# A change to a kernel

A Trainium2 kernel in Tile for eight cores. Each change is traced through the code before it is run; then its result is given, and at the end why.

## The reference

~~~python
import numpy as np
import jax
import jax.numpy as jnp
def _softmax(x, axis=-1):
    return jax.nn.softmax(x, axis=axis)
def _gelu(x):
    return jax.nn.gelu(x, approximate=True)
def _silu(x):
    return jax.nn.silu(x)
def _sigmoid(x):
    return jax.nn.sigmoid(x)
def _layernorm(x, axis=-1, eps=1e-05):
    m = jnp.mean(x, axis=axis, keepdims=True)
    v = jnp.var(x, axis=axis, keepdims=True)
    return (x - m) / jnp.sqrt(v + eps)
def _scatter_add(tgt, idx, src, axis=0):
    return tgt.at[idx].add(src)
def _segment_sum(src, seg, n):
    return jax.ops.segment_sum(src, seg, n)
kernel_name = 'mk_sandwich_d1_jaxref_r4_2d3a0d'
def setup_float32(seed: int=0):
    np.random.seed(seed)
    _w = jnp.asarray
    def _L0_attn_setup():
        import jax, jax.numpy as jnp
        import numpy as np
        D_MODEL = 512
        NHEAD = 16
        HEAD_DIM = D_MODEL // NHEAD
        B, L = (4, 1024)
        LN_EPS = 1e-05
        def _decay_lambda(beta):
            tiny = jnp.finfo(jnp.float32).tiny
            return jnp.clip(1.0 - jnp.power(2.0, -beta), tiny, 1.0 - 1e-09)
        def _retention_scan(v, lam):
            v_t = jnp.moveaxis(v, 1, 0)
            lam_b = lam[None, :, None]
            def step(state, vt):
                state = lam_b * state + vt
                return (state, state)
            init = jnp.zeros_like(v_t[0])
            _, out = jax.lax.scan(step, init, v_t)
            return jnp.moveaxis(out, 0, 1)
        def _layernorm(y, gamma, beta):
            mu = jnp.mean(y, axis=-1, keepdims=True)
            var = jnp.mean(jnp.square(y - mu), axis=-1, keepdims=True)
            return (y - mu) * jax.lax.rsqrt(var + LN_EPS) * gamma + beta
        key = jax.random.key(0)
        ks = jax.random.split(key, 8)
        s = 1.0 / np.sqrt(D_MODEL)
        x = jax.random.normal(ks[0], (B, L, D_MODEL), dtype=jnp.float32)
        Wq = jax.random.uniform(ks[1], (D_MODEL, D_MODEL), jnp.float32, -s, s)
        Wv = jax.random.uniform(ks[2], (D_MODEL, D_MODEL), jnp.float32, -s, s)
        Wo = jax.random.uniform(ks[3], (D_MODEL, D_MODEL), jnp.float32, -s, s)
        Wg = jax.random.uniform(ks[4], (D_MODEL, D_MODEL), jnp.float32, -s, s)
        ln_gamma = jnp.ones((D_MODEL,), jnp.float32)
        ln_beta = jnp.zeros((D_MODEL,), jnp.float32)
        beta = 5.0 + 1.0 * (jnp.arange(NHEAD, dtype=jnp.float32) / float(NHEAD))
        return {'x': x, 'Wq': Wq, 'Wv': Wv, 'Wo': Wo, 'Wg': Wg, 'ln_gamma': ln_gamma, 'ln_beta': ln_beta, 'beta': beta}
    _L0_attn_in = _L0_attn_setup()
    def _L0_ffn_setup():
        import jax, jax.numpy as jnp
        import numpy as np
        B, S, H, I = (1, 64, 512, 1536)
        def _quantized_matmul(x, w, scale):
            wq = w.astype(jnp.float8_e4m3fn).astype(x.dtype)
            y = jnp.einsum('bsi,io->bso', x, wq)
            return y * scale
        key = jax.random.key(0)
        ks = jax.random.split(key, 7)
        return {'x': jax.random.normal(ks[0], (B, S, H), dtype=jnp.float32), 'gate_w': jax.random.normal(ks[1], (H, I), dtype=jnp.float32) * 0.02, 'up_w': jax.random.normal(ks[2], (H, I), dtype=jnp.float32) * 0.02, 'down_w': jax.random.normal(ks[3], (I, H), dtype=jnp.float32) * 0.02, 'gate_scale': jax.random.uniform(ks[4], (I,), dtype=jnp.float32, minval=0.5, maxval=1.5), 'up_scale': jax.random.uniform(ks[5], (I,), dtype=jnp.float32, minval=0.5, maxval=1.5), 'down_scale': jax.random.uniform(ks[6], (H,), dtype=jnp.float32, minval=0.5, maxval=1.5)}
    _L0_ffn_in = _L0_ffn_setup()
    _d = {'L0_attn_x': _L0_attn_in['x'], 'L0_attn_Wq': _L0_attn_in['Wq'], 'L0_attn_Wv': _L0_attn_in['Wv'], 'L0_attn_Wo': _L0_attn_in['Wo'], 'L0_attn_Wg': _L0_attn_in['Wg'], 'L0_attn_ln_gamma': _L0_attn_in['ln_gamma'], 'L0_attn_ln_beta': _L0_attn_in['ln_beta'], 'L0_attn_beta': _L0_attn_in['beta'], 'L0_ffn_gate_w': _L0_ffn_in['gate_w'], 'L0_ffn_up_w': _L0_ffn_in['up_w'], 'L0_ffn_down_w': _L0_ffn_in['down_w'], 'L0_ffn_gate_scale': _L0_ffn_in['gate_scale'], 'L0_ffn_up_scale': _L0_ffn_in['up_scale'], 'L0_ffn_down_scale': _L0_ffn_in['down_scale']}
    _x0 = _d['L0_attn_x']
    _d['L0_attn_x'] = jax.random.normal(jax.random.fold_in(jax.random.key(0), 1), (4, 1024, 512), dtype=_x0.dtype)
    del _x0
    return _d
def reference_float32(L0_attn_x, L0_attn_Wq, L0_attn_Wv, L0_attn_Wo, L0_attn_Wg, L0_attn_ln_gamma, L0_attn_ln_beta, L0_attn_beta, L0_ffn_gate_w, L0_ffn_up_w, L0_ffn_down_w, L0_ffn_gate_scale, L0_ffn_up_scale, L0_ffn_down_scale):
    def _L0_attn_ref(x, Wq, Wv, Wo, Wg, ln_gamma, ln_beta, beta):
        import jax, jax.numpy as jnp
        import numpy as np
        D_MODEL = 512
        NHEAD = 16
        HEAD_DIM = D_MODEL // NHEAD
        B, L = (4, 1024)
        LN_EPS = 1e-05
        def _decay_lambda(beta):
            tiny = jnp.finfo(jnp.float32).tiny
            return jnp.clip(1.0 - jnp.power(2.0, -beta), tiny, 1.0 - 1e-09)
        def _retention_scan(v, lam):
            v_t = jnp.moveaxis(v, 1, 0)
            lam_b = lam[None, :, None]
            def step(state, vt):
                state = lam_b * state + vt
                return (state, state)
            init = jnp.zeros_like(v_t[0])
            _, out = jax.lax.scan(step, init, v_t)
            return jnp.moveaxis(out, 0, 1)
        def _layernorm(y, gamma, beta):
            mu = jnp.mean(y, axis=-1, keepdims=True)
            var = jnp.mean(jnp.square(y - mu), axis=-1, keepdims=True)
            return (y - mu) * jax.lax.rsqrt(var + LN_EPS) * gamma + beta
        Bsz, Ls, D = x.shape
        lam = _decay_lambda(beta)
        q = (x @ Wq.T).reshape(Bsz, Ls, NHEAD, HEAD_DIM)
        v = (x @ Wv.T).reshape(Bsz, Ls, NHEAD, HEAD_DIM)
        ret = _retention_scan(v, lam)
        out = (q * ret).reshape(Bsz, Ls, D)
        out = _layernorm(out, ln_gamma, ln_beta)
        g = jax.nn.silu(x @ Wg.T)
        out = out * g
        return out @ Wo.T
    def _L0_ffn_ref(x, gate_w, up_w, down_w, gate_scale, up_scale, down_scale):
        import jax, jax.numpy as jnp
        import numpy as np
        B, S, H, I = (1, 64, 512, 1536)
        def _quantized_matmul(x, w, scale):
            wq = w.astype(jnp.float8_e4m3fn).astype(x.dtype)
            y = jnp.einsum('bsi,io->bso', x, wq)
            return y * scale
        gate = jax.nn.silu(_quantized_matmul(x, gate_w, gate_scale))
        up = _quantized_matmul(x, up_w, up_scale)
        fuse = gate * up
        return _quantized_matmul(fuse, down_w, down_scale)
    x = L0_attn_x
    x = x + _layernorm(_L0_attn_ref(_layernorm(x, axis=-1), L0_attn_Wq, L0_attn_Wv, L0_attn_Wo, L0_attn_Wg, L0_attn_ln_gamma, L0_attn_ln_beta, L0_attn_beta), axis=-1)
    x = x + _layernorm(_L0_ffn_ref(_layernorm(x, axis=-1), L0_ffn_gate_w, L0_ffn_up_w, L0_ffn_down_w, L0_ffn_gate_scale, L0_ffn_up_scale, L0_ffn_down_scale), axis=-1)
    return x
def setup_inputs():
    return {k: jnp.asarray(v).astype(jnp.bfloat16) for k, v in setup_float32(0).items()}
def reference(**inputs):
    out = reference_float32(**{k: v.astype(jnp.float32) for k, v in inputs.items()})
    return jax.tree.map(lambda v: v.astype(jnp.bfloat16), out)
~~~

## The kernel

This version passes the check below. Parts that the changes do not touch are left out, as marked.

~~~python
import numpy as np
from concourse import mybir
from concourse.libnrt import (
    PhysicalAddress,
    get_dma_mask_from_physical,
    logical_to_physical_core_id,
)
P = 128
D = 512
H = 16
T = 512
NT = 4
HT = 256
EPS = 1e-5
BF = mybir.dt.bfloat16
F32 = mybir.dt.float32
I32 = mybir.dt.int32
ALU = mybir.AluOpType
ACTF = mybir.ActivationFunctionType
AX = mybir.AxisListType
GROUPS = [list(range(8))]
WN = ("Wv", "Wq", "Wg", "Wo")
# ... lines 23 to 36 left out
def _target(arm, rank):
    lg = arm.logical
    phys = logical_to_physical_core_id(lg - lg % 8 + rank, arm.node_id_4, trn_type="TRN2")
    pa = PhysicalAddress.from_phys(phys, node_id=arm.node_id_4)
    return pa, get_dma_mask_from_physical(arm.pa.phys, phys)
def kernel(tc, ins, outs):
    nc = tc.nc
    V, S, G, TE = nc.vector, nc.scalar, nc.gpsimd, nc.tensor
    ET = mybir.EngineType
# ... lines 46 to 61 left out
    ):
        with tc.manual_schedule(engines={ET.Pool, ET.DVE, ET.PE, ET.Activation, ET.SP}):
            wTs = [sb.tile([P, 8, HT], BF, name=f"wT{k}") for k in range(4)]
            s0r = sb.tile([P, 4], F32, name="s0r")
            wf = [sb.tile([P, 8, 768], BF, name=f"wf{k}") for k in range(3)]
# ... lines 67 to 70 left out
            recv = [sb.tile([P, 8, D], BF, name=f"recv{j}") for j in range(NT)]
            G.memset(s0r[:], 0.0)
            own = [sb.tile([P, 2, D], BF, name=f"own{h}") for h in range(2)]
            wn = [sb.tile([P, HT], BF, name=f"wn{k}") for k in range(3)]
            wno = sb.tile([64, D], BF, name="wno")
            ids = sb.tile([P, P + 12], BF, name="ids")
            ident, qsel, expo = ids[:, 0:P], ids[:, P : P + 4], ids[:, P + 4 :].bitcast(F32)
            be16 = sb.tile([P, H], BF, name="be16")
            beta = ins["L0_attn_beta"]
            wsh = sb.tile([P, 3, 768], BF, name="wsh")
            ds_bc = sb.tile([P, HT], BF, name="ds_bc")
            rows = sb.tile([19, P], BF, name="rows")
            dgam = sb.tile([P, 4, P], BF, name="dgam")
            gb4 = sb.tile([P, D], BF, name="gb4")
            hls = [sb.tile([P, P], BF, name=f"hl{k}") for k in range(4)]
            for t in (gb4, *hls):
                G.memset(t[:], 0.0)
            def load_own(h):
                nc.sync.dma_start(
                    out=own[h][:],
                    in_=x[0, h * HT : (h + 1) * HT, :].rearrange("(j p) d -> p j d", p=P),
                )
            def load_row(k, n):
                r = ins[f"L0_{n}"][:].rearrange("(j p) -> j p", p=P)
                nc.sync.dma_start(out=rows[k : k + r.shape[0], :], in_=r)
            def load_ffn(k):
                if k < 2:
                    nc.sync.dma_start(out=wsh[:, k, :], in_=ins[f"L0_ffn_{('gate', 'up')[k]}_w"][:, :])
                else:
                    nc.sync.dma_start(
                        out=wsh[:, 2, :].rearrange("p (s f) -> p s f", s=3),
                        in_=ins["L0_ffn_down_w"][:, :].rearrange("(s p) f -> p s f", p=P),
                    )
# ... lines 104 to 116 left out
            half = sb.tile([P, 4], F32, name="half")
            V.memset(half[:], 0.5)
            mhalf = sb.tile([P, 2], F32, name="mhalf")
            V.memset(mhalf[:], -0.5)
            avg = sb.tile([P, 2], BF, name="avg")
            V.memset(avg[:, 0:1], -1.0 / D)
            V.memset(avg[:, 1:2], 1.0 / D)
            warm = sb.tile([P, D], BF, name="warm")
            V.memset(warm[:], 0.0)
            pw = pm.tile([P, D], F32, name="mm")
            for _ in range(4):
                TE.matmul(pw[:], warm[:, 0:P], warm[:], start=True, stop=True)
            xn = [sb.tile([P, 2, D], BF, name=f"xn{h}") for h in range(2)]
            xnT = [sb.tile([P, 4, HT], BF, name=f"xnT{h}") for h in range(2)]
            ret = [sb.tile([P, 4, HT], F32, name=f"ret{h}") for h in range(2)]
            p_t = [sb.tile([P, 4, HT], BF, name=f"p{h}") for h in range(2)]
            p2 = [sb.tile([P, 4, HT], BF, name="pp")] * 2
            g_t = [sb.tile([P, 4, HT], BF, name=f"g{h}") for h in range(2)]
            o_t = [sb.tile([P, 4, HT], BF, name=f"o{h}") for h in range(2)]
            tmp = [sb.tile([P, 2, D], BF, name=f"tmp{h}") for h in range(2)]
            x2 = [sb.tile([P, 2, D], BF, name=f"x2{h}") for h in range(2)]
            x2n = [sb.tile([P, 2, D], BF, name=f"x2n{h}") for h in range(2)]
            x2T = [sb.tile([P, 4, HT], BF, name=f"x2T{h}") for h in range(2)]
            fu = [sb.tile([P, 12, HT], BF, name=f"fu{h}") for h in range(2)]
            stage = [sb.tile([P, D], BF, name=f"stage{j}") for j in range(NT)]
            wt1 = [sb.tile([P, HT], BF, name=f"wt1{k}") for k in range(4)]
            vec = sb.tile([P, 19], F32, name="vec")
            def small(w, name, dt=F32):
                return wk.tile([P, w], dt, name=name)
            def power(n, src, sign):
                y = wk.tile([P, 2], F32, name="ry")
                e = half if sign > 0 else mhalf
                G.tensor_tensor(y[:, 0:n], src, e[:, 0:n], ALU.pow)
                return y
            def rsqrt_eps(n, var):
                l, y = small(2, "lnv"), small(2, "rsv")
                S.activation(l[:, 0:n], var, ACTF.Ln, bias=EPS)
                S.activation(y[:, 0:n], l[:, 0:n], ACTF.Exp, scale=-0.5)
                return y
            def wtile(k, d, m):
                return wTs[k][:, 2 * m + d // 2, (d % 2) * P : (d % 2 + 1) * P]
            def wo(m):
                return wTs[3][:, :, m * 64 : (m + 1) * 64]
# ... lines 160 to 163 left out
            ) as cc:
                sem_w, sem_s, sem_f, sem_o = cc.sems[0:4], cc.sems[4], cc.sems[5:8], cc.sems[8:]
                def gather(dst, src, sem):
                    inc = cc.remote_dma_broadcast_einops(
                        dst, src, remote_sem=sem, repeat="R p f -> S p R f"
                    )
                    cc.wait_inc(sem, inc, acquire=[dst])
                def w_transpose(k):
                    ps = pt.tile([P, 2, P], BF, name="tp")
                    for d in range(2):
                        TE.transpose(ps[:, d, :], wn[k][:, d * P : (d + 1) * P], ident)
                    S.activation(wt1[k][:], ps[:].rearrange("p a b -> p (a b)"), ACTF.Copy)
                def wo_transpose():
                    ps = pt.tile([P, 4, 64], BF, name="tp")
                    for m in range(4):
                        TE.transpose(ps[:, m, :], wno[:, m * P : (m + 1) * P], ident[0:64, 0:64])
                    S.activation(wt1[3][:], ps[:].rearrange("p m o -> p (m o)"), ACTF.Copy)
                def w_gather(k):
                    gather(wTs[k][:], wt1[k][:], sem_w[k])
                def bn(src):
                    st = small(6, "st")
                    V.bn_stats(out=st[:], in_=src)
                    return st
                def transp(ps, src, j):
                    for d in range(4):
                        TE.transpose(ps[:, d, j, :], src[:, j, d * P : (d + 1) * P], ident)
                pr = sb.tile([P, H], F32, name="pr")
                lam16 = sb.tile([P, H], F32, name="lam16")
                lnl = sb.tile([P, H], F32, name="lnl")
                lam = sb.tile([P, 4], F32, name="lam")
                wdec = sb.tile([P, NT, H], BF, name="wdec")
                mv = [wk.tile([P, 2, 2], F32, name="mv") for _ in range(2)]
                def norm(dst, src, mean, r):
                    V.tensor_scalar(dst, src, mean, r, ALU.subtract, ALU.mult)
                def aggr(h, sts):
                    for j in range(2):
                        V.bn_aggr(out=mv[h][:, j, :], in_=sts[j][:])
                    return rsqrt_eps(2, mv[h][:, :, 1])
                def norm_x(h, rs):
                    for j in range(2):
                        norm(xn[h][:, j, :], own[h][:, j, :], mv[h][:, j, 0:1], rs[:, j : j + 1])
                def x_transpose(h, a, pool=pv, name="vq"):
                    ps = pool.tile([P, 2, 2, P], BF, name=name)
                    for j in range(2):
                        for d in range(2):
                            TE.transpose(
                                ps[:, d, j, :], xn[h][:, j, (2 * a + d) * P : (2 * a + d + 1) * P], ident
                            )
                    return ps
                def x_evac(h, a, ps, on_dve=False):
                    dst, src = xnT[h][:, 2 * a : 2 * a + 2, :], ps[:].rearrange("p d j t -> p d (j t)")
                    if on_dve:
                        V.tensor_copy(dst, src)
                    else:
                        S.activation(dst, src, ACTF.Copy)
                def heat(n, w=D):
                    pw = pm.tile([P, D], F32, name="mm")
                    for _ in range(n):
                        TE.matmul(pw[:, 0:w], warm[:, 0:P], warm[:, 0:w], start=True, stop=True)
# ... lines 223 to 252 left out
                psA = pv.tile([P, 4, H], F32, name="vq")
# ... lines 254 to 259 left out
                Asb = sb.tile([P, 4, H], BF, name="Asb")
                V.tensor_copy(Asb[:], psA[:])
                x_evac(1, 0, x_transpose(1, 0, pt, "tp"))
                psS = pv.tile([P, 4, 4], F32, name="vq")
# ... lines 264 to 269 left out
                ssel = sb.tile([P, 4, 4], F32, name="ssel")
                s0w = sb.tile([P, 4], F32, name="s0w")
# ... lines 272 to 275 left out
                for arm in tc.SwitchCoreId([ET.Pool], n=256):
                    r = arm.logical % 8
                    if r % 2 == 0:
# ... lines 279 to 282 left out
                        )
                    else:
                        cc.wait_inc(sem_s, 1, acquire=[s0r[:]])
                lsel = sb.tile([P, 4, 4], F32, name="lsel")
# ... lines 287 to 291 left out
                qA = sb.tile([P, 3, 768], BF, name="qA")
                qW = [sb.tile([P, 768], BF, name=f"qW{k}") for k in range(3)]
                U16 = mybir.dt.uint16
                def quant_step(k):
                    for _ in quant_steps(k):
                        pass
                def quant_steps(k):
                    a, w = qA[:, k, :], wsh[:, k, :]
                    V.tensor_scalar(a.bitcast(U16), w.bitcast(U16), 0x7F80, None, ALU.bitwise_and)
                    yield
                    V.tensor_scalar(a, a, 2.0**-6, 24.0, ALU.max, ALU.mult)
                    yield
                scl = sb.tile([P, 3, HT], F32, name="scl")
                def scales():
                    for i in range(3):
                        S.activation(scl[:, i, :], ds_bc[:], ACTF.Copy, scale=vec[:, 12 + i : 13 + i])
                def quant_add(k):
                    G.tensor_tensor(wsh[:, k, :], wsh[:, k, :], qA[:, k, :], ALU.add)
                def quant_sub(k):
                    G.tensor_tensor(qW[k][:], wsh[:, k, :], qA[:, k, :], ALU.subtract)
                    if k == 2:
                        q3 = qW[k][:].rearrange("p (s f) -> p s f", s=3)
                        G.tensor_tensor(q3, q3, scl[:], ALU.mult)
                    gather(wf[k][:], qW[k][:], sem_f[k])
                def proj(ps, k, h, m, ds=range(4)):
                    for d in ds:
                        TE.matmul(ps, wtile(k, d, m), xnT[h][:, d, :], start=(d == 0), stop=(d == 3))
                pvq = [[None] * 4 for _ in range(2)]
                def vq(h, m, pool=pv, name="vq"):
                    pvq[h][m] = pool.tile([P, 2, HT], F32, name=name)
                    proj(pvq[h][m][:, 0, :], 0, h, m)
                    proj(pvq[h][m][:, 1, :], 1, h, m)
                both = slice(0, HT)
                tiles = [slice(j * P, (j + 1) * P) for j in range(2)]
                def scan(h, m, c=both):
                    if c.start:
                        first = ret[h][:, m, c.start - 1 : c.start]
                    else:
                        first = ret[0][:, m, HT - 1 : HT] if h else s0r[:, m : m + 1]
                    n = c.stop - c.start
                    V.tensor_tensor_scan(
                        ret[h][:, m, c], lam[:, m : m + 1].to_broadcast([P, n]), pvq[h][m][:, 0, c],
                        first, ALU.mult, ALU.add,
                    )
                def pmul(h, m, c=both):
                    V.tensor_tensor(p_t[h][:, m, c], ret[h][:, m, c], pvq[h][m][:, 1, c], ALU.mult)
                def psq(h, mm, c=both):
                    S.activation(
                        p2[h][:, 2 * mm : 2 * mm + 2, c], p_t[h][:, 2 * mm : 2 * mm + 2, c], ACTF.Square
                    )
                def gproj(h, mm, pg=None, qs=range(2)):
                    if pg is None:
                        pg = pm.tile([P, 2, HT], F32, name="mm")
                    for q in qs:
                        proj(pg[:, q, :], 2, h, 2 * mm + q)
                    return pg
                def gate(h, mm, pg):
                    S.activation(g_t[h][:, 2 * mm : 2 * mm + 2, :], pg[:], ACTF.Silu)
                def outproj(src, j, dst, ms=range(4)):
                    for m in ms:
                        TE.matmul(
                            dst.rearrange("p (r o) -> p r o", r=8), src[:, m, j * P : (j + 1) * P], wo(m),
                            start=(m == 0), stop=(m == 3),
                        )
                class A:
                    def __init__(self, h, j):
                        self.h, self.j, self.c = h, j, tiles[j]
                        self.hl = hls[2 * h + j]
                    def sums(self):
                        self.pst = pt.tile([P, 2], F32, name="tp")
                        for k, src in enumerate((p_t[self.h], p2[self.h])):
                            for m in range(4):
                                TE.matmul(
                                    self.pst[:, k : k + 1], src[:, m, self.c], avg[:, k : k + 1],
                                    start=(m == 0), stop=(m == 3),
                                )
                    def small(self):
                        nm, mu, vr, self.sv = (small(1, n) for n in ("nm", "mu", "vr", "sv1"))
                        V.tensor_copy(nm[:], self.pst[:, 0:1])
                        V.tensor_scalar(mu[:], self.pst[:, 0:1], -1.0, None, ALU.mult)
                        V.tensor_copy(self.hl[:, 0:1], self.pst[:, 0:1])
                        V.scalar_tensor_tensor(
                            vr[:], nm[:], mu[:, 0:1], self.pst[:, 1:2], ALU.mult, ALU.add
                        )
                        V.tensor_tensor(self.hl[:, 1:2], nm[:], self.hl[:, 0:1], ALU.subtract)
                        V.tensor_scalar(self.sv[:], vr[:], EPS, EPS, ALU.add, ALU.max)
                    def dev(self):
                        G.tensor_tensor(self.hl[:, 2:3], self.sv[:], half[:, 0:1], ALU.pow)
                    def rows(self):
                        psr = pt.tile([P, P], BF, name="tp")
                        TE.transpose(psr[:], self.hl[:], ident)
                        self.hlT = wk.tile([P, P], BF, name="hlT3")
                        if self.j and not self.h:
                            S.activation(self.hlT[:], psr[:], ACTF.Copy)
                        else:
                            V.tensor_copy(self.hlT[:], psr[:])
                    def gam(self):
                        pool, name = (pm, "mm") if self.h else (pv, "vq")
                        self.pM = pool.tile([P, 4, P], F32, name=name)
                        for m in range(4):
                            TE.matmul(
                                self.pM[:, m, :], dgam[:, m, :], p_t[self.h][:, m, self.c],
                                start=(m == 0), stop=False,
                            )
                    def shift(self):
                        for m in range(4):
                            TE.matmul(
                                self.pM[:, m, :], gb4[:, m * P : (m + 1) * P], self.hlT[:],
                                start=False, stop=(m == 3),
                            )
                    def gate(self, mm):
                        b = slice(2 * mm, 2 * mm + 2)
                        V.tensor_tensor(
                            o_t[self.h][:, b, self.c], self.pM[:, b, :], g_t[self.h][:, b, self.c], ALU.mult
                        )
                class Z:
                    def __init__(self, h, j, pz, sv):
                        self.h, self.j, self.pz, self.sv = h, j, pz, sv
                    def stats(self):
                        self.st = bn(self.pz[:])
                    def r1(self):
                        self.mv = small(2, "zmv")
                        V.bn_aggr(out=self.mv[:], in_=self.st[:])
                        vz = small(1, "vz")
                        V.scalar_tensor_tensor(
                            vz[:], self.sv, EPS, self.mv[:, 1:2], ALU.mult, ALU.add
                        )
                        self.rz = power(1, vz[:], -1)
                    def prep(self):
                        own_mv = mv[self.h][:, self.j, :]
                        self.mo, vo = own_mv[:, 0:1], own_mv[:, 1:2]
                        self.mo2, self.ve = small(1, "mo2"), small(1, "ve")
                        V.tensor_scalar(self.mo2[:], self.mo, 2.0, None, ALU.mult)
                        V.tensor_scalar(self.ve[:], vo, EPS, None, ALU.add)
                    def cross(self):
                        sx, self.nc = small(1, "sx"), small(1, "nc")
                        jk = w2.tile([P, D], BF, name="jk")
                        V.scalar_tensor_tensor(
                            jk[:], self.pz[:], 2.0 / D, own[self.h][:, self.j, :],
                            ALU.mult, ALU.mult, accum_out=sx[:],
                        )
                        V.scalar_tensor_tensor(
                            self.nc[:], self.mv[:, 0:1], self.mo2[:, 0:1], sx[:], ALU.mult, ALU.subtract
                        )
                    def comb(self):
                        u, v = small(1, "u"), small(1, "v")
                        self.m = small(1, "zm")
                        rz = self.rz[:, 0:1]
                        V.scalar_tensor_tensor(u[:], self.mv[:, 1:2], rz, self.nc[:], ALU.mult, ALU.subtract)
                        V.scalar_tensor_tensor(v[:], u[:], rz, self.ve[:], ALU.mult, ALU.add)
                        V.tensor_scalar(v[:], v[:], EPS, None, ALU.max)
                        self.rx = power(1, v[:], -1)
                        V.scalar_tensor_tensor(self.m[:], self.mv[:, 0:1], rz, self.mo, ALU.mult, ALU.add)
                    def add(self):
                        h, j = self.h, self.j
                        V.scalar_tensor_tensor(
                            tmp[h][:, j, :], self.pz[:], self.rz[:, 0:1], own[h][:, j, :], ALU.mult, ALU.add
                        )
                    def norm(self):
                        h, j = self.h, self.j
                        norm(x2n[h][:, j, :], tmp[h][:, j, :], self.m[:, 0:1], self.rx[:, 0:1])
                    def resid(self):
                        h, j = self.h, self.j
                        nmc = small(1, "nmc")
                        V.scalar_tensor_tensor(
                            nmc[:], self.mv[:, 0:1], -1.0, self.rz[:, 0:1], ALU.mult, ALU.mult
                        )
                        S.activation(x2[h][:, j, :], tmp[h][:, j, :], ACTF.Identity, bias=nmc[:, 0:1])
                def gate_up(h, i, pgu, c, ks=range(2), out=None):
                    for k in ks:
                        for d in range(4):
                            TE.matmul(
                                pgu[:, k, out or c],
                                wf[k][:, 2 * d + i // 6, (i % 6) * P : (i % 6 + 1) * P],
                                x2T[h][:, d, c], start=(d == 0), stop=(d == 3),
                            )
                def ffn_mm(h, i):
                    pgu = pv.tile([P, 2, HT], F32, name="vq")
                    gate_up(h, i, pgu, slice(0, HT))
                    return pgu
                def ffn(h, i, pgu=None):
                    if pgu is None:
                        pgu = ffn_mm(h, i)
                    act_mul(h, i, pgu, slice(0, HT))
                def act_mul(h, i, pgu, c):
                    mul(h, i, pgu, c, act(i, pgu, c))
                def act(i, pgu, c):
                    gt = wk.tile([P, HT], BF, name="gt")
                    S.activation(gt[:, c], pgu[:, 0, c], ACTF.Silu, scale=vec[:, i : i + 1])
                    return gt
                def mul(h, i, pgu, c, gt):
                    V.tensor_tensor(fu[h][:, i, c], pgu[:, 1, c], gt[:, c], ALU.mult)
                def pair_mm(h, i, j):
                    pgu = pv.tile([P, 2, 2, P], F32, name="vq")
                    for q in range(2):
                        gate_up(h, i + q, pgu[:, :, q, :], tiles[j], out=slice(0, P))
                    gt = wk.tile([P, 2, P], BF, name="gt2")
                    for q in range(2):
                        S.activation(
                            gt[:, q, :], pgu[:, 0, q, :], ACTF.Silu, scale=vec[:, i + q : i + q + 1]
                        )
                    return pgu, gt
                def pair_mul(h, i, j, pair):
                    pgu, gt = pair
                    V.tensor_tensor(fu[h][:, i : i + 2, tiles[j]], pgu[:, 1, :, :], gt[:], ALU.mult)
                def down(h, j, py=None, part=range(12)):
                    if py is None:
                        py = (pm if h else pt).tile([P, D], F32, name="mm" if h else "tp")
                    for i in part:
                        q, s = i // 3, i % 3
                        TE.matmul(
                            py[:].rearrange("p (h f) -> p h f", h=2),
                            fu[h][:, i, j * P : (j + 1) * P],
                            wf[2][:, 2 * q : 2 * q + 2, s * HT : (s + 1) * HT],
                            start=(i == 0), stop=(i == 11),
                        )
                    return py
                class Y:
                    def __init__(self, h, j, py=None):
                        self.h, self.j, self.py = h, j, py
                    def stats(self):
                        self.st = bn(self.py[:])
                    def r(self):
                        self.mv = small(2, "ymv")
                        V.bn_aggr(out=self.mv[:], in_=self.st[:])
                        v = small(1, "yv")
                        V.tensor_scalar(v[:], self.mv[:, 1:2], EPS, None, ALU.add)
                        self.ry = power(1, v[:], -1)
                    def fin(self):
                        h, j = self.h, self.j
                        jj = 2 * h + j
                        yn = w2.tile([P, D], BF, name="yn")
                        norm(yn[:], self.py[:], self.mv[:, 0:1], self.ry[:, 0:1])
                        V.tensor_tensor(stage[jj][:], yn[:], x2[h][:, j, :], ALU.add)
                        self.send([jj])
                    def last(self):
                        h, j = self.h, self.j
                        st = wk.tile([P, 3, 6], F32, name="st3")
                        pools = [(pt, "tp"), (pv, "vq"), (pv, "vq")] if j else [(pm, "mm"), (pm, "mm"), (pt, "tp")]
                        py = [pool.tile([P, w], F32, name=name) for (pool, name), w in zip(pools, (HT, P, P))]
# ... lines 532 to 550 left out
                    def last_norm(self):
                        h, j, py = self.h, self.j, self.py
                        nb = small(1, "nb")
                        yn = [w2.tile([P, HT], BF, name=f"yn{a}") for a in range(2)]
# ... lines 555 to 564 left out
                    def last_fin(self):
                        h, j = self.h, self.j
                        jj = 2 * h + j
                        for a in range(2):
                            V.tensor_tensor(
                                stage[jj][:, cols[a]], self.yn[a][:], x2[h][:, j, cols[a]], ALU.add
                            )
                        self.send([n for n, p in enumerate(pieces) if p[0] == jj])
# ... lines 573 to 589 left out
                def x2_transpose(h, j):
                    pool, name = [(pt, "tp"), (pv, "vq"), (pm, "mm"), (pm, "mm")][2 * h + j]
                    psx = pool.tile([P, 4, P], BF, name=name)
                    for d in range(4):
                        TE.transpose(psx[:, d, :], x2n[h][:, j, d * P : (d + 1) * P], ident)
                    c = slice(j * P, (j + 1) * P)
                    if j == 1 and h == 1:
                        V.tensor_copy(x2T[h][:, :, c], psx[:])
                    else:
                        S.activation(x2T[h][:, :, c], psx[:], ACTF.Copy)
                vq(0, 0)
                psv = pt.tile([P, 19], BF, name="tp")
                TE.transpose(psv[:], rows[:], ident[0:19, 0:19])
                quant_step(0)
                S.activation(vec[:], psv[:], ACTF.Copy)
                wo_transpose()
                S.preload_act_table_set("silu_and_others")
                quant_step(1)
                w_gather(3)
                quant_add(0)
                quant_sub(0)
                quant_add(1)
                for m in range(4):
                    S.activation(dgam[:, m, :], ident, ACTF.Copy, scale=vec[:, 15 + m : 16 + m])
                for m in range(1, 4):
                    vq(0, m)
                for m in range(4):
                    scan(0, m, tiles[0])
                    pmul(0, m, tiles[0])
                    if m % 2:
                        psq(0, m // 2, tiles[0])
                a = [A(0, j) for j in range(2)]
                z = [Z(0, j, None, None) for j in range(2)]
                pg = gproj(0, 0)
                gate(0, 0, pg)
                px = x_transpose(1, 1, pt, "tp")
                scan(0, 0, tiles[1])
                pmul(0, 0, tiles[1])
                scan(0, 1, tiles[1])
                pg = gproj(0, 1, None, (0,))
                a[0].sums()
                a[0].small()
                a[0].dev()
                quant_sub(1)
                x_evac(1, 1, px)
                gproj(0, 1, pg, (1,))
                pmul(0, 1, tiles[1])
                psq(0, 0, tiles[1])
                gate(0, 1, pg)
                scan(0, 2, tiles[1])
                pmul(0, 2, tiles[1])
                a[0].gam()
                pg = gproj(1, 0, None, (0,))
                proj(pg[:, 1, :], 2, 1, 1, range(2))
                a[0].rows()
                proj(pg[:, 1, :], 2, 1, 1, range(2, 4))
                scan(0, 3, tiles[1])
                gate(1, 0, pg)
                pmul(0, 3, tiles[1])
                psq(0, 1, tiles[1])
                a[0].shift()
                a[0].gate(0)
                a[0].gate(1)
                q2 = quant_steps(2)
                next(q2)
                pg = gproj(1, 1, None, (0,))
                z[0].sv = a[0].sv[:]
                z[0].pz = pm.tile([P, D], F32, name="mm")
                outproj(o_t[0], 0, z[0].pz[:], ms=(0, 1))
                a[1].sums()
                a[1].small()
                a[1].dev()
                outproj(o_t[0], 0, z[0].pz[:], ms=(2, 3))
                a[1].gam()
                proj(pg[:, 1, :], 2, 1, 3, range(2))
                a[1].rows()
                proj(pg[:, 1, :], 2, 1, 3, range(2, 4))
                gate(1, 1, pg)
                scales()
                z[0].prep()
                next(q2)
                z[0].stats()
                z[0].r1()
                z[0].cross()
                a[1].shift()
                vq(1, 0)
                z[0].comb()
                a[1].gate(0)
                a[1].gate(1)
                quant_add(2)
                z[0].add()
                z[0].norm()
                z[1].sv = a[1].sv[:]
                z[1].pz = pv.tile([P, D], F32, name="vq")
                vq(1, 1, pm, "mm")
                outproj(o_t[0], 1, z[1].pz[:])
                z[1].prep()
                z[1].stats()
                z[1].r1()
                pvq[1][2] = pm.tile([P, 2, HT], F32, name="mm")
                proj(pvq[1][2][:, 0, :], 0, 1, 2)
                x2_transpose(0, 0)
                z[1].cross()
                z[1].comb()
                proj(pvq[1][2][:, 1, :], 1, 1, 2)
                quant_sub(2)
                pr = [pair_mm(0, i, 0) for i in (0, 2)]
                z[1].add()
                pair_mul(0, 0, 0, pr[0])
                z[1].norm()
                pair_mul(0, 2, 0, pr[1])
                scan(1, 0)
                pr = [pair_mm(0, 4, 0)]
                x2_transpose(0, 1)
                pmul(1, 0)
                pair_mul(0, 4, 0, pr[0])
                pr = pair_mm(0, 6, 0)
                scan(1, 1)
                pair_mul(0, 6, 0, pr)
                pmul(1, 1)
                psq(1, 0)
                for i in (0, 2, 4, 6):
                    pr = pair_mm(0, i, 1)
                    if i == 2:
                        vq(1, 3, pm, "mm")
                    pair_mul(0, i, 1, pr)
                    if i == 0:
                        scan(1, 2)
                        pmul(1, 2)
                    if i == 4:
                        scan(1, 3)
                        pmul(1, 3)
                        psq(1, 1)
                ffn(0, 8)
                b = [A(1, j) for j in range(2)]
                ffn(0, 9)
                pgu = pv.tile([P, 2, HT], F32, name="vq")
                gate_up(0, 10, pgu, both, ks=(0,))
                for f in b:
                    f.sums()
                gate_up(0, 10, pgu, both, ks=(1,))
                for f in b:
                    f.small()
                    f.dev()
                ffn(0, 10, pgu)
                for f in b:
                    f.gam()
                pgu = pv.tile([P, 2, HT], F32, name="vq")
                gate_up(0, 11, pgu, both, ks=(0,))
                for f in b:
                    f.rows()
                gate_up(0, 11, pgu, both, ks=(1,))
                for f in b:
                    f.shift()
                b[0].gate(0)
                b[0].gate(1)
                ffn(0, 11, pgu)
                b[1].gate(0)
                b[1].gate(1)
                y0 = down(0, 0, None, range(4))
                for f in z:
                    f.resid()
                z = [Z(1, j, pm.tile([P, D], F32, name="mm"), b[j].sv[:]) for j in range(2)]
                for f in z:
                    f.prep()
                for f in z:
                    outproj(o_t[1], f.j, f.pz[:])
                z[0].stats()
                z[0].r1()
                z[0].cross()
                z[0].comb()
                z[1].stats()
                z[1].r1()
                z[0].add()
                z[0].norm()
                z[1].cross()
                z[1].comb()
                z[1].add()
                z[1].norm()
                y0 = Y(0, 0, down(0, 0, y0, range(4, 12)))
                py = down(0, 1, None, range(6))
                x2_transpose(1, 0)
                y1 = Y(0, 1, down(0, 1, py, range(6, 12)))
                pgu = [pv.tile([P, 2, HT], F32, name="vq") for _ in range(3)]
                for i in range(3):
                    gate_up(1, i, pgu[i], tiles[0])
                x2_transpose(1, 1)
                for f in z:
                    f.resid()
                y0.stats()
                y0.r()
                y0.fin()
                for i in range(3):
                    gate_up(1, i, pgu[i], tiles[1])
                for i in range(8):
                    ffn(1, i, pgu[i] if i < 3 else None)
                    if i == 1:
                        y1.stats()
                    if i == 2:
                        y1.r()
                    if i == 3:
                        y1.fin()
                halves = [slice(j * P, (j + 1) * P) for j in range(2)]
                pgu = [pv.tile([P, 2, HT], F32, name="vq") for _ in range(4)]
                ys = [Y(1, j) for j in range(2)]
                for k in range(4):
                    gate_up(1, 8 + k, pgu[k], halves[0])
                    act_mul(1, 8 + k, pgu[k], halves[0])
                ys[0].last()
                for k in range(4):
                    gate_up(1, 8 + k, pgu[k], halves[1])
                    gt = act(8 + k, pgu[k], halves[1])
                    if k == 2:
# ... lines 803 to 820 left out
~~~

## The check

Each version is built for the chip and then run in the instruction-level simulator with its race detector on. The run must end, and the outputs must be finite and agree with the reference within bounds. A version can fail by a data race, a semaphore race, a deadlock, NaN or inf, wrong values, a read of memory that it has not written, or a refusal by the build. The simulator fills memory that was never written with NaN and refuses most reads of bytes that still belong to an earlier tile. Tile gives a tile its slot at its first write; tiles of one tag take their slots in the order in which the code first writes them, while other ready work may be reordered; a deadlock over slots is found when the kernel is built.

## Change 1, to the kernel above

~~~diff
--- before.py
+++ after.py
@@ -293,14 +293,9 @@
                 qW = [sb.tile([P, 768], BF, name=f"qW{k}") for k in range(3)]
                 U16 = mybir.dt.uint16
                 def quant_step(k):
-                    for _ in quant_steps(k):
-                        pass
-                def quant_steps(k):
                     a, w = qA[:, k, :], wsh[:, k, :]
                     V.tensor_scalar(a.bitcast(U16), w.bitcast(U16), 0x7F80, None, ALU.bitwise_and)
-                    yield
                     V.tensor_scalar(a, a, 2.0**-6, 24.0, ALU.max, ALU.mult)
-                    yield
                 scl = sb.tile([P, 3, HT], F32, name="scl")
                 def scales():
                     for i in range(3):
@@ -335,10 +330,8 @@
                     )
                 def pmul(h, m, c=both):
                     V.tensor_tensor(p_t[h][:, m, c], ret[h][:, m, c], pvq[h][m][:, 1, c], ALU.mult)
-                def psq(h, mm, c=both):
-                    S.activation(
-                        p2[h][:, 2 * mm : 2 * mm + 2, c], p_t[h][:, 2 * mm : 2 * mm + 2, c], ACTF.Square
-                    )
+                def psq(h, lo, hi, c=both):
+                    S.activation(p2[h][:, lo:hi, c], p_t[h][:, lo:hi, c], ACTF.Square)
                 def gproj(h, mm, pg=None, qs=range(2)):
                     if pg is None:
                         pg = pm.tile([P, 2, HT], F32, name="mm")
@@ -616,8 +609,10 @@
                 for m in range(4):
                     scan(0, m, tiles[0])
                     pmul(0, m, tiles[0])
-                    if m % 2:
-                        psq(0, m // 2, tiles[0])
+                    if m == 2:
+                        psq(0, 0, 3, tiles[0])
+                    if m == 3:
+                        psq(0, 3, 4, tiles[0])
                 a = [A(0, j) for j in range(2)]
                 z = [Z(0, j, None, None) for j in range(2)]
                 pg = gproj(0, 0)
@@ -625,54 +620,51 @@
                 px = x_transpose(1, 1, pt, "tp")
                 scan(0, 0, tiles[1])
                 pmul(0, 0, tiles[1])
-                scan(0, 1, tiles[1])
-                pg = gproj(0, 1, None, (0,))
+                pg = pm.tile([P, 2, HT], F32, name="mm")
+                proj(pg[:, 0, :], 2, 0, 2, range(2))
                 a[0].sums()
+                proj(pg[:, 0, :], 2, 0, 2, range(2, 4))
                 a[0].small()
                 a[0].dev()
                 quant_sub(1)
                 x_evac(1, 1, px)
                 gproj(0, 1, pg, (1,))
+                scan(0, 1, tiles[1])
                 pmul(0, 1, tiles[1])
-                psq(0, 0, tiles[1])
+                psq(0, 0, 2, tiles[1])
                 gate(0, 1, pg)
                 scan(0, 2, tiles[1])
                 pmul(0, 2, tiles[1])
                 a[0].gam()
                 pg = gproj(1, 0, None, (0,))
-                proj(pg[:, 1, :], 2, 1, 1, range(2))
                 a[0].rows()
-                proj(pg[:, 1, :], 2, 1, 1, range(2, 4))
+                gproj(1, 0, pg, (1,))
+                gate(1, 0, pg)
                 scan(0, 3, tiles[1])
-                gate(1, 0, pg)
-                pmul(0, 3, tiles[1])
-                psq(0, 1, tiles[1])
                 a[0].shift()
                 a[0].gate(0)
+                pmul(0, 3, tiles[1])
+                psq(0, 2, 4, tiles[1])
                 a[0].gate(1)
-                q2 = quant_steps(2)
-                next(q2)
+                quant_step(2)
                 pg = gproj(1, 1, None, (0,))
                 z[0].sv = a[0].sv[:]
-                z[0].pz = pm.tile([P, D], F32, name="mm")
+                z[0].pz = pv.tile([P, D], F32, name="vq")
                 outproj(o_t[0], 0, z[0].pz[:], ms=(0, 1))
+                outproj(o_t[0], 0, z[0].pz[:], ms=(2, 3))
                 a[1].sums()
                 a[1].small()
                 a[1].dev()
-                outproj(o_t[0], 0, z[0].pz[:], ms=(2, 3))
+                z[0].prep()
+                z[0].stats()
                 a[1].gam()
-                proj(pg[:, 1, :], 2, 1, 3, range(2))
+                gproj(1, 1, pg, (1,))
+                gate(1, 1, pg)
                 a[1].rows()
-                proj(pg[:, 1, :], 2, 1, 3, range(2, 4))
-                gate(1, 1, pg)
-                scales()
-                z[0].prep()
-                next(q2)
-                z[0].stats()
+                vq(1, 0, pm, "mm")
                 z[0].r1()
                 z[0].cross()
                 a[1].shift()
-                vq(1, 0)
                 z[0].comb()
                 a[1].gate(0)
                 a[1].gate(1)
@@ -682,11 +674,12 @@
                 z[1].sv = a[1].sv[:]
                 z[1].pz = pv.tile([P, D], F32, name="vq")
                 vq(1, 1, pm, "mm")
+                scales()
                 outproj(o_t[0], 1, z[1].pz[:])
                 z[1].prep()
                 z[1].stats()
                 z[1].r1()
-                pvq[1][2] = pm.tile([P, 2, HT], F32, name="mm")
+                pvq[1][2] = pv.tile([P, 2, HT], F32, name="vq")
                 proj(pvq[1][2][:, 0, :], 0, 1, 2)
                 x2_transpose(0, 0)
                 z[1].cross()
@@ -699,54 +692,54 @@
                 z[1].norm()
                 pair_mul(0, 2, 0, pr[1])
                 scan(1, 0)
-                pr = [pair_mm(0, 4, 0)]
+                pmul(1, 0)
+                pr = pair_mm(0, 4, 0)
                 x2_transpose(0, 1)
-                pmul(1, 0)
-                pair_mul(0, 4, 0, pr[0])
+                pair_mul(0, 4, 0, pr)
+                scan(1, 1)
                 pr = pair_mm(0, 6, 0)
-                scan(1, 1)
+                pmul(1, 1)
                 pair_mul(0, 6, 0, pr)
-                pmul(1, 1)
-                psq(1, 0)
-                for i in (0, 2, 4, 6):
-                    pr = pair_mm(0, i, 1)
-                    if i == 2:
-                        vq(1, 3, pm, "mm")
-                    pair_mul(0, i, 1, pr)
-                    if i == 0:
-                        scan(1, 2)
-                        pmul(1, 2)
-                    if i == 4:
-                        scan(1, 3)
-                        pmul(1, 3)
-                        psq(1, 1)
-                ffn(0, 8)
+                scan(1, 2)
+                pmul(1, 2)
+                pr = pair_mm(0, 0, 1)
+                psq(1, 0, 2)
+                vq(1, 3, pm, "mm")
+                pair_mul(0, 0, 1, pr)
+                scan(1, 3)
+                pr = pair_mm(0, 2, 1)
+                pmul(1, 3)
+                psq(1, 2, 4)
+                pair_mul(0, 2, 1, pr)
+                pr = pair_mm(0, 4, 1)
+                pair_mul(0, 4, 1, pr)
+                pr = pair_mm(0, 6, 1)
                 b = [A(1, j) for j in range(2)]
-                ffn(0, 9)
-                pgu = pv.tile([P, 2, HT], F32, name="vq")
-                gate_up(0, 10, pgu, both, ks=(0,))
                 for f in b:
                     f.sums()
-                gate_up(0, 10, pgu, both, ks=(1,))
                 for f in b:
                     f.small()
                     f.dev()
-                ffn(0, 10, pgu)
+                pair_mul(0, 6, 1, pr)
+                ffn(0, 8)
                 for f in b:
                     f.gam()
                 pgu = pv.tile([P, 2, HT], F32, name="vq")
-                gate_up(0, 11, pgu, both, ks=(0,))
-                for f in b:
-                    f.rows()
-                gate_up(0, 11, pgu, both, ks=(1,))
-                for f in b:
-                    f.shift()
+                gate_up(0, 9, pgu, both, ks=(0,))
+                b[0].rows()
+                gate_up(0, 9, pgu, both, ks=(1,))
+                b[1].rows()
+                b[0].shift()
                 b[0].gate(0)
                 b[0].gate(1)
-                ffn(0, 11, pgu)
+                ffn(0, 9, pgu)
+                pgu = pv.tile([P, 2, HT], F32, name="vq")
+                gate_up(0, 10, pgu, both, ks=(0,))
+                b[1].shift()
                 b[1].gate(0)
                 b[1].gate(1)
-                y0 = down(0, 0, None, range(4))
+                gate_up(0, 10, pgu, both, ks=(1,))
+                ffn(0, 10, pgu)
                 for f in z:
                     f.resid()
                 z = [Z(1, j, pm.tile([P, D], F32, name="mm"), b[j].sv[:]) for j in range(2)]
@@ -757,6 +750,7 @@
                 z[0].stats()
                 z[0].r1()
                 z[0].cross()
+                ffn(0, 11)
                 z[0].comb()
                 z[1].stats()
                 z[1].r1()
@@ -766,23 +760,18 @@
                 z[1].comb()
                 z[1].add()
                 z[1].norm()
-                y0 = Y(0, 0, down(0, 0, y0, range(4, 12)))
-                py = down(0, 1, None, range(6))
+                y0 = Y(0, 0, down(0, 0))
+                py = down(0, 1, None, range(4))
                 x2_transpose(1, 0)
-                y1 = Y(0, 1, down(0, 1, py, range(6, 12)))
-                pgu = [pv.tile([P, 2, HT], F32, name="vq") for _ in range(3)]
-                for i in range(3):
-                    gate_up(1, i, pgu[i], tiles[0])
                 x2_transpose(1, 1)
+                y1 = Y(0, 1, down(0, 1, py, range(4, 12)))
                 for f in z:
                     f.resid()
                 y0.stats()
                 y0.r()
                 y0.fin()
-                for i in range(3):
-                    gate_up(1, i, pgu[i], tiles[1])
                 for i in range(8):
-                    ffn(1, i, pgu[i] if i < 3 else None)
+                    ffn(1, i)
                     if i == 1:
                         y1.stats()
                     if i == 2:
~~~

### Trace

1. Hunks, in order.
- `quant_steps` generator folded into `quant_step`; touches `qA[:, k]`, `wsh[:, k]`.
- `psq` takes `lo, hi` instead of `mm`; touches `p2`, `p_t`.
- First-half loop: `psq(0, 0, 3)` at m=2, `psq(0, 3, 4)` at m=3.
- Gate projection of block 2 split by `d` around `a[0].sums()`; scans, `pmul` and `psq` of `tiles[1]` reordered.
- `z[0].pz` goes from pm/"mm" to pv/"vq"; `vq(1, 0)` goes from pv to pm; `quant_step(2)` whole; `scales()` later.
- `pvq[1][2]` goes from pm to pv.
- The pair loop over `(0, *, 1)` unrolled; `b` statistics earlier; `ffn(0, 8..11)` respread; `b[1].shift` inside chunk 10.
- `down(0, 0)` in one piece, `down(0, 1)` split 4 + 8; both x2 transposes of h=1 before the rest; the three early `gate_up(1, i)` tiles dropped.

2. `quant_step(k)`. It does the mask, then `V.tensor_scalar(a, a, 2.0**-6, 24.0, ALU.max, ALU.mult)`, the two steps that the generator gave. Is step 2 for k=2 still before `quant_add(2)`? `quant_step(2)` stands after `a[0].gate(1)` and `quant_add(2)` after `a[1].gate(1)`. No `next(q2)` is left over. Closed.

3. `psq` ranges. At m=2, `psq(0, 0, 3, tiles[0])` reads `p_t[0][:, 0:3]`, written by `pmul` of m=0, 1, 2. At m=3, `3:4` follows `pmul(0, 3)`. For `tiles[1]`: `0:2` stands after `pmul(0, 1)`, and `2:4` after `pmul(0, 3)`. For h=1: `0:2` after `pmul(1, 1)` and `2:4` after `pmul(1, 3)`. Every column of `p2` is thus written before `sums` reads it.
`p2` is one buffer for both halves. Does `psq(1, 0, 2)` overwrite what `a[1].sums()` needs? `a[1].sums()` is traced well before it, and Tile tracks write-after-read. `b` sums come after `psq(1, 2, 4)`. Values hold.

4. Gate indices. `proj(pg[:, 0, :], 2, 0, 2, range(2))` and `range(2, 4)`: k=2, h=0, m=2, which is `2*mm + q` for mm=1, q=0. start at d=0, stop at d=3. `gproj(0, 1, pg, (1,))` gives m=3. `gproj(1, 0, pg, (1,))` gives m=1, and `gproj(1, 1, pg, (1,))` m=3. The start on `pg[:, 1]` clears written-bits of the bank, but group 0 has stopped; the Trainium skill's PSUM page says bits are cleared, not data. The matmuls of `sums` between the two pieces write a pt bank, a different tile. Reads of `xnT[1]` come after `x_evac(1, 1, px)`. Closed.

5. Tag "mm" in pm. The pool sizes are in lines left out; the two `z` tiles for h=1 held together show at least 2, and 2 is assumed. First writes from the gate projections on, up to `ys[0].last()`: pg(0,0), pg(0,1), pg(1,0), pg(1,1), vq(1,0), vq(1,1), vq(1,3), b pM 0, b pM 1, z pz 0, z pz 1, x2T(1,0), x2T(1,1).
- vq(1,0) wants pg(1,0): freed by `gate(1, 0)` on ScalarE.
- vq(1,1) wants pg(1,1): `gate(1, 1, pg)` precedes.
- vq(1,3) wants vq(1,0): `pmul(1, 0)` stands before it on VectorE, and waits only for matmuls already issued.
- b pM want vq(1,1) and vq(1,3): `pmul(1, 1)`, `pmul(1, 3)` earlier.
- z pz want the b gates; x2T want `z[j].add()`.
No wait points at a later instruction of PE. Two slots suffice.

6. Tag "vq" in pv. The four `pgu` held together near the end show at least 4. First writes: vq(0,0..3), a0 pM, z0 pz, a1 pM, z1 pz, pvq[1][2], pair 0, pair 2, pair 4, x2T(0,1), pair 6, then the second pairs and chunks.
- a0 pM: `pmul(0, 0, tiles[1])` has freed a slot. z0 pz: `pmul(0, 1, tiles[1])`. a1 pM: `pmul(0, 2, ...)`. z1 pz: `pmul(0, 3, ...)`. pvq[1][2]: a0 pM, freed by `a[0].gate(1)`.
- pair 0 wants a1 pM: gates earlier. pair 2 wants z0 pz: `z[0].add()` earlier. pair 4 wants z1 pz: `z[1].add()` earlier.
- x2T(0,1): live are pvq[1][2] (until `pmul(1, 2)`) and pair 4. Pair 0 and pair 2 are released by `pair_mul(0, 0, 0)` and `pair_mul(0, 2, 0)`, both earlier on VectorE.

7. Suspicion: would slots taken in strict rotation hang here? x2T(0,1) is four first writes after pvq[1][2], so a rotation would make it wait for `pmul(1, 2)`. On VectorE that stands behind `pair_mul(0, 6, 0)`, whose matmuls are on PE behind x2T(0,1): a cycle. But Tile's scheduler allocates from a free pool, so the long-lived slot is passed over and the slot of pair 0 or 2 is taken. With that rule the cycle does not form. This is the point with least margin. From pair 6 on, until the four `pgu` near the end, at most pvq[1][2] and a few short tiles live.

8. Tag "tp" in pt (2 assumed). px and a0 pst are live together; `x_evac(1, 1, px)` and `a[0].small()` free them before `a[0].rows()`. a1 pst then psr: freed by `small` and by the ScalarE copy. x2T(0,0) is evacuated by ScalarE. The two b psts both live, freed by the two `small`; then b0 psr and b1 psr, freed by VectorE copies. `down(0, 0)` and `down(0, 1)` take both, and `fin` frees them before `last`. No third live tile.

9. Cross-engine order. `a[1].rows()` needs `a[1].dev()` on GpSimd, which is behind `quant_sub(1)` and its gather; every core has that same order. `z[0].r1()` comes after `a[1].small()`; a0's and a1's `sv` live together in wk, as they also did with the old placement. VectorE `z[0].stats()` waits for `outproj` issued in full before `a[1].sums()` on PE, and `outproj` waits for `a[0].gate`. No loop.
`b[1].shift()` between the two halves of chunk 10 writes a pm bank; its `hlT` copy precedes it on VectorE. VectorE does `ffn(0, 9)` before `b[1].gate`, matching PE's order.

10. `scales()` writes `scl` on ScalarE after `vq(1, 1)`; the only reader, `G.tensor_tensor(q3, q3, scl[:], ALU.mult)` in `quant_sub(2)`, comes later. `vec` was filled earlier. Closed.

11. Coverage of `fu[0]`. Pairs 0, 2, 4, 6 are done for tile 0 and for tile 1, each with its `pair_mul`; chunks 8, 9, 10, 11 by `ffn` over `both`. Chunk 9 has ks 0 then 1 before `ffn(0, 9, pgu)`; chunk 10 likewise. `ffn(0, 11)` allocates its own. All twelve stand before `down(0, 0)`. `down(0, 1)` gets `range(4)` and `range(4, 12)`: start at 0, stop at 11, each once; the transposes between write pm. `ffn(1, i)` for 0..7 needs both tiles of `x2T[1]`, and both transposes precede.

12. `resid` of the old `z` still precedes the rebind to the new `Z` list, so the old `rz` and `zmv` are read before the new list allocates its own. `z[0].pz` in PSUM pairs with SBUF `own`, so each VectorE instruction has one PSUM tensor input. `Y.last`, `send` and the collective internals are partly left out and their printed callers keep their order.

13. Weighing: no missing write, wrong index or closed wait cycle appears in the printed lines. The riskiest new access is the first write of x2T(0,1) in "vq" with pvq[1][2] still held; it closes by `pair_mul(0, 0, 0, pr[0])`, which frees a slot in time under free-pool allocation. The forecast is a pass, with a slot deadlock as the residual risk.

Verdict before the run: it passes the check (chance of passing: 80 in 100).

### Result

The version passed the check.

## Why change 1 passed

A near version gave wrong values:

~~~text
AssertionError: relative error 7.630627e-01 > 2e-2
assert 0.7630627017120429 < 0.02
~~~

From that version to this one:

~~~diff
--- before.py
+++ after.py
@@ -294,12 +294,7 @@
                 U16 = mybir.dt.uint16
                 def quant_step(k):
-                    for _ in quant_steps(k):
-                        pass
-                def quant_steps(k):
                     a, w = qA[:, k, :], wsh[:, k, :]
                     V.tensor_scalar(a.bitcast(U16), w.bitcast(U16), 0x7F80, None, ALU.bitwise_and)
-                    yield
                     V.tensor_scalar(a, a, 2.0**-6, 24.0, ALU.max, ALU.mult)
-                    yield
                 scl = sb.tile([P, 3, HT], F32, name="scl")
                 def scales():
@@ -652,6 +647,5 @@
                 psq(0, 2, 4, tiles[1])
                 a[0].gate(1)
-                q2 = quant_steps(2)
-                next(q2)
+                quant_step(2)
                 pg = gproj(1, 1, None, (0,))
                 z[0].sv = a[0].sv[:]
@@ -683,5 +677,4 @@
                 scales()
                 outproj(o_t[0], 1, z[1].pz[:])
-                next(q2)
                 z[1].prep()
                 z[1].stats()
@@ -719,7 +712,7 @@
                 psq(1, 2, 4)
                 pair_mul(0, 2, 1, pr)
-                for i in (4, 6):
-                    pr = pair_mm(0, i, 1)
-                    pair_mul(0, i, 1, pr)
+                pr = pair_mm(0, 4, 1)
+                pair_mul(0, 4, 1, pr)
+                pr = pair_mm(0, 6, 1)
                 b = [A(1, j) for j in range(2)]
                 for f in b:
@@ -728,4 +721,5 @@
                     f.small()
                     f.dev()
+                pair_mul(0, 6, 1, pr)
                 ffn(0, 8)
                 for f in b:
@@ -733,15 +727,18 @@
                 pgu = pv.tile([P, 2, HT], F32, name="vq")
                 gate_up(0, 9, pgu, both, ks=(0,))
-                for f in b:
-                    f.rows()
+                b[0].rows()
                 gate_up(0, 9, pgu, both, ks=(1,))
-                for f in b:
-                    f.shift()
+                b[1].rows()
+                b[0].shift()
                 b[0].gate(0)
                 b[0].gate(1)
                 ffn(0, 9, pgu)
+                pgu = pv.tile([P, 2, HT], F32, name="vq")
+                gate_up(0, 10, pgu, both, ks=(0,))
+                b[1].shift()
                 b[1].gate(0)
                 b[1].gate(1)
-                ffn(0, 10)
+                gate_up(0, 10, pgu, both, ks=(1,))
+                ffn(0, 10, pgu)
                 for f in z:
                     f.resid()
~~~

The riskiest place is the fp8 rounding of the down weights, `wsh[:, 2]`. `quant_add(2)` adds `qA[:, 2]` and `quant_sub(2)` subtracts it again. The sum rounds correctly only if both read the same finished value, 24 × max(masked exponent, 2^-6).

In the passing version `quant_step(2)` runs both `V.tensor_scalar` lines right after `a[0].gate(1)`. The unchanged `quant_add(2)` stands later, after `a[1].gate(1)`, and `quant_sub(2)` later still.

The near version ran only the mask at that point. Its second `next(q2)` stood after `outproj(o_t[0], 1, z[1].pz[:])`, below `quant_add(2)`. So w + e was formed, with e the masked power of two, and then about 24·max(e, 2^-6) was subtracted. For e at least 2^-6 that leaves roughly w − 23e instead of rounded w.

Those weights then went through `gather(wf[k][:], qW[k][:], sem_f[k])` into every down projection. That gives finite, badly wrong outputs, as `relative error 7.630627e-01 > 2e-2` reports. Tile orders accesses as the code writes them, so the misplaced step is no race. The rule comes from the code: finish both steps before the add. The remaining lines that differ move PE and VectorE work without changing which values are read.

On a chip. No chip run of this version is shown, and a pass in the simulator leaves that open.

The trace in hindsight. The forecast was right. Step 2 decided it: it places `quant_step(2)` ahead of `quant_add(2)` and notes that no `next(q2)` is left over, which is exactly what the near version had wrong. It treats this as a quick check, though, while step 13 names the x2T(0,1) slot as the riskiest access. Steps 5, 6 and 8 rest on pool sizes in left-out lines, taken as 2, at least 4, and 2. Step 7 rests on how Tile hands out slots; since the version built and passed, the feared cycle under strict rotation did not form.

To carry over. When a step split by a generator is moved or merged, check that every part of it stands before the first reader of the buffer it rewrites in place, here `quant_add(2)` before `quant_sub(2)`; the order written fixes the value read even when no race exists.
